# A change to a kernel

A Trainium2 kernel in Tile for eight cores. Each change is traced through the code before it is run; then its result is given, and at the end why.

## The inputs

From the reference program:

~~~python
kernel_name = 'mk_adj_preln_d1_adj_r2_3937d6'
_drawn_inputs = setup_float32
def setup_float32(seed: int=0):
    np.random.seed(seed)
    _w = jnp.asarray
    def _rec_inputs():
        import jax
        import jax.numpy as jnp
        _gk = jax.random.key(0)
        x = 7.22e-05 + 1 * jax.random.normal(jax.random.fold_in(_gk, 1), (8, 2048, 128), jnp.float32)
        _a = jax.random.bernoulli(jax.random.fold_in(_gk, 2), 0.000976562, (2048, 2048))
        _a = jnp.logical_or(_a, jnp.swapaxes(_a, -1, -2))
        _a = jnp.logical_or(_a, jnp.eye(2048, dtype=bool))
        _af = _a.astype(jnp.float32)
        _af = _af * jax.random.uniform(jax.random.fold_in(_gk, 3), (2048, 2048), jnp.float32, 0.05, 0.119748)
        adj = _af
        return (x, adj)
    x, adj = _rec_inputs()
    def _L0_gnn_setup():
        import jax, jax.numpy as jnp
        import numpy as np
        B, N, F_IN, F_OUT = (8, 2048, 128, 128)
        key = jax.random.key(0)
        k1, k2, k3 = jax.random.split(key, 3)
        H = jax.random.normal(k1, (B, N, F_IN), dtype=jnp.float32)
        W = jax.random.normal(k2, (F_IN, F_OUT), dtype=jnp.float32) * (1.0 / np.sqrt(F_IN))
        A = jax.random.normal(k3, (N, N), dtype=jnp.float32) * (1.414 * np.sqrt(2.0 / (N + N)))
        return {'H': H, 'W': W, 'A': A}
    _L0_gnn_all = _L0_gnn_setup()
    _L0_gnn_in = {k: v for k, v in _L0_gnn_all.items() if k in ('W',)}
    del _L0_gnn_all
    return {'x': x, 'adj': adj, 'L0_gnn_W': _L0_gnn_in['W']}
def setup_float32(seed=0):
    import zlib
    import numpy as np
    out = dict(_drawn_inputs(seed))
    spreads = {}
    factors = {}
    for name, (base, spread) in spreads.items():
        noise = np.random.default_rng([zlib.crc32(name.encode()), seed]).standard_normal(out[name].shape)
        drawn = base * np.exp(spread * noise) if base else spread * noise
        out[name] = jnp.asarray(drawn.astype(out[name].dtype))
    for name, factor in factors.items():
        out[name] = (out[name] * factor).astype(out[name].dtype)
    return out
def setup_inputs():
    return {k: jnp.asarray(v).astype(jnp.bfloat16) for k, v in setup_float32(0).items()}
~~~

## The kernel

This version passes the check below.

~~~python
from concourse import bass, mybir
from concourse.libnrt import ArmIdentity, get_dma_mask_from_physical
from concourse.masks import make_identity
F32 = mybir.dt.float32
BF = mybir.dt.bfloat16
ALU = mybir.AluOpType
ACT = mybir.ActivationFunctionType
AX = mybir.AxisListType
ET = mybir.EngineType
B, N, F = 8, 2048, 128
NR = 8
NB = N // NR
T = 16
EPS = 1e-5
N_ARMS = 512
WARM1 = 24
WARM2 = 6
TINY = 1e-37
def input_shard_spec():
    return {"x": (None, ("core_a", "core_b", "hbm"), None)}
def _chip_of(arm):
    base = arm.logical - arm.logical % 8
    first = arm.pa.phys - arm.pa.pnc
    chip = {}
    for k in range(N_ARMS):
        a = ArmIdentity(k, n=N_ARMS)
        if base <= a.logical < base + 8 and a.node_id_4 == arm.node_id_4:
            chip[a.logical - base] = a.pa
    assert len(chip) == 8 and all(p.rid == arm.pa.rid for p in chip.values())
    return chip
def _plan():
    plan = {}
    for k in range(N_ARMS):
        arm = ArmIdentity(k, n=N_ARMS)
        chip = _chip_of(arm)
        masks = {r: get_dma_mask_from_physical(chip[r].phys, chip[0].phys) for r in range(1, NR)}
        plan[arm.logical, arm.node_id_4] = (arm.logical % 8, chip[0], masks)
    return plan
PLAN = _plan()
def kernel(tc, ins, outs):
    nc = tc.nc
    x, adj, W = ins["x"], ins["adj"], ins["L0_gnn_W"]
    out = outs[0]
    from contextlib import ExitStack
    with ExitStack() as st:
        pool = st.enter_context(tc.sbuf_pool(name="sb", bufs=1))
        psp = st.enter_context(tc.psum_pool(name="psp", bufs=8))
        zsp = st.enter_context(tc.sbuf_pool(name="zs", bufs=3))
        def bank():
            return psp.tile([128, 512], F32, name="bank")
        H = [pool.tile([128, T, F], BF, name=f"H{b}") for b in range(B)]
        G = [pool.tile([128, NR, 2 * F], BF, name=f"G{b}") for b in range(B)]
        O = [pool.tile([128, 2 * F], BF, name=f"O{b}") for b in range(B)]
        da = pool.tile([128, T], F32, name="da")
        tcc = st.enter_context(
            tc.collective(
                replica_groups=[list(range(8))],
                shared_outs=[h[:] for h in H] + [g[:] for g in G] + [da[:]],
                sems=20,
            )
        )
        sem_d, sem_lh, sem_lo = tcc.sems[17:20]
        xs = pool.tile([128, B, 2, F], BF, name="xs")
        xf = xs[:].rearrange("p b j f -> p b (j f)")
        xv = x[:, :, :].rearrange("b (p j) f -> p b (j f)", j=2)
        for k in range(2):
            nc.scalar.dma_start(out=xf[:, 2 * k : 2 * k + 2, :], in_=xv[:, 2 * k : 2 * k + 2, :])
        p_sp = nc.sync.partition_id()
        p_dve = nc.vector.partition_id()
        acol = pool.tile([128, T, NB], BF, name="acol")
        arow = [pool.tile([128, N], BF, name=f"arow{i}") for i in range(2)]
        acol_src = adj[:, bass.ds(p_sp * NB, NB)].rearrange("(p t) n -> p t n", t=T)
        for i in range(2):
            nc.sync.dma_start(out=arow[i][:], in_=adj[bass.ds(p_sp * NB + 128 * i, 128), :])
        CUTS = (0, 4, 8, 12, 14, 16)
        for lo, hi in zip(CUTS, CUTS[1:]):
            nc.sync.dma_start(out=acol[:, lo:hi, :], in_=acol_src[:, lo:hi, :])
        nc.sync.dma_start(out=xf[:, 4:8, :], in_=xv[:, 4:8, :])
        w = pool.tile([F, F], BF, name="w")
        nc.sync.dma_start(out=w[:], in_=W[:, :])
        st.enter_context(tc.manual_schedule(engines={ET.DVE, ET.PE, ET.Activation, ET.Pool}))
        ident = pool.tile([128, 128], BF, name="ident")
        make_identity(nc, ident[:])
        ones = pool.tile([128, 128], BF, name="ones")
        nc.vector.memset(ones[:], 1.0)
        junk = pool.tile([128, 256], BF, name="junk")
        nc.vector.memset(junk[:], 0.0)
        def warm(n):
            ps = bank()
            for _ in range(n):
                nc.tensor.matmul(ps[:, 0:NB], ones[:], junk[:], start=True, stop=True)
        epst = pool.tile([128, 1], F32, name="epst")
        nc.vector.memset(epst[:], EPS)
        tiny = pool.tile([128, 1], F32, name="tiny")
        nc.vector.memset(tiny[:], TINY)
        dummy = pool.tile([128, 1], F32, name="dummy")
        nc.scalar.activation(out=dummy[:], in_=epst[:], func=ACT.Sqrt)
        mask = pool.tile([128, 16], F32, name="mask")
        nc.vector.tensor_copy(out=mask[:], in_=ident[:, bass.ds(p_dve * 16, 16)])
        warm(WARM1)
        stt = pool.tile([128, 2 * B, 6], F32, name="stats")
        small = {n: pool.tile([128, 2 * B], F32, name=n) for n in ("ms", "df", "v2", "rs", "nmr")}
        hp = pool.tile([128, B, 2, F], BF, name="hp")
        yn = pool.tile([128, B, 2, F], BF, name="yn")
        def stats(b):
            for j in range(2):
                nc.vector.bn_stats(out=stt[:, 2 * b + j, :], in_=xs[:, b, j, :])
        def moments(b0, b1):
            sl = slice(2 * b0, 2 * b1)
            ms, df, v2, rs, nmr = (small[n][:, sl] for n in ("ms", "df", "v2", "rs", "nmr"))
            q = stt[:, sl, :]
            nc.vector.tensor_tensor(out=df, in0=q[:, :, 1], in1=q[:, :, 4], op=ALU.subtract)
            nc.vector.tensor_tensor(out=v2, in0=q[:, :, 2], in1=q[:, :, 5], op=ALU.add)
            nc.vector.scalar_tensor_tensor(out=df, in0=df, scalar=0.25, in1=df, op0=ALU.mult, op1=ALU.mult)
            nc.vector.tensor_tensor(out=ms, in0=q[:, :, 1], in1=q[:, :, 4], op=ALU.add)
            nc.vector.scalar_tensor_tensor(out=v2, in0=v2, scalar=1.0 / F, in1=df, op0=ALU.mult, op1=ALU.add)
            nc.scalar.activation(out=v2, in_=v2, func=ACT.Sqrt, bias=epst[:])
            nc.vector.reciprocal(out=rs, in_=v2)
            nc.vector.scalar_tensor_tensor(out=nmr, in0=ms, scalar=-0.5, in1=rs, op0=ALU.mult, op1=ALU.mult)
        def norm_act(b):
            for j in range(2):
                k = 2 * b + j
                nc.scalar.activation(
                    out=hp[:, b, j, :], in_=xs[:, b, j, :], func=ACT.Relu,
                    scale=small["rs"][:, k : k + 1], bias=small["nmr"][:, k : k + 1],
                )
        def norm_dve(b0, b1):
            for b in range(b0, b1):
                for j in range(2):
                    k = 2 * b + j
                    nc.vector.tensor_scalar(
                        out=yn[:, b, j, :], in0=xs[:, b, j, :], scalar1=small["rs"][:, k : k + 1],
                        scalar2=small["nmr"][:, k : k + 1], op0=ALU.mult, op1=ALU.add,
                    )
            nc.vector.tensor_scalar(
                out=hp[:, b0:b1, :, :], in0=yn[:, b0:b1, :, :], scalar1=0.0, scalar2=None, op0=ALU.max
            )
        for b in range(4):
            stats(b)
        moments(0, 4)
        norm_dve(0, 2)
        for b in range(2, 4):
            norm_act(b)
        def send_h(b):
            inc = tcc.remote_dma_broadcast_einops(
                H[b][:], hp[:, b, :, :], remote_sem=tcc.sems[b], local_sem=sem_lh,
                repeat="R (q e) j f -> S (R q) (e j) f", sizes={"e": 8, "j": 2},
            )
            tcc.wait_inc(tcc.sems[b], inc, acquire=[H[b][:]])
        send_h(0)
        def half(i):
            return slice(128 * i, 128 * i + 128)
        Sf = pool.tile([128, T * (NB + 1)], BF, name="S")
        S = Sf[:, 0 : T * NB].rearrange("p (t n) -> p t n", n=NB)
        Sdiag = Sf[:, :].rearrange("p (t m) -> p t m", m=NB + 1)[:, :, 0:NB:16]
        banks = [bank() for _ in range(T // 2)]
        def rows(i):
            art = arow[i][:].rearrange("p (m t) -> p m t", t=T)
            for t in range(T):
                c = NB * (t % 2) + 128 * i
                nc.tensor.matmul(
                    banks[t // 2][:, c : c + 128], art[:, :, t], ident[:], start=(i == 0 and t % 2 == 0), stop=False
                )
        def evac(ps, t0, t1, act):
            dst = S[:, t0:t1, :]
            psv = ps.rearrange("p (k n) -> p k n", n=NB)
            if act:
                nc.scalar.activation(out=dst, in_=psv, func=ACT.Relu, scale=0.5)
            else:
                nc.vector.tensor_scalar(out=dst, in0=psv, scalar1=0.5, scalar2=0.0, op0=ALU.mult, op1=ALU.max)
        def cols(c):
            nc.tensor.matmul(banks[c][:], ident[:], acol[:, 2 * c : 2 * c + 2, :], start=False, stop=True)
            if c < T // 2 - 1:
                evac(banks[c][:], 2 * c, 2 * c + 2, c % 2 == 0)
            else:
                for k in range(2):
                    evac(banks[c][:, NB * k : NB * k + NB], 2 * c + k, 2 * c + k + 1, k == 0)
        def degree(c):
            for t in range(2 * c, 2 * c + 2):
                nc.tensor.matmul(dps, ones[:], S[:, t, :], start=(t == 0), stop=(t == T - 1))
        rows(0)
        rows(1)
        dps = bank()[:, 0:NB]
        for c in range(4):
            cols(c)
        degree(0)
        degree(1)
        cols(4)
        cols(5)
        degree(2)
        cols(6)
        degree(3)
        cols(7)
        stats(4)
        stats(5)
        for c in range(4, 8):
            degree(c)
        drec = pool.tile([128, NB], F32, name="drec")
        dsq = pool.tile([128, NB], F32, name="dsq")
        nc.scalar.activation(out=dsq[:], in_=dps, func=ACT.Sqrt, bias=tiny[:])
        dinc = tcc.remote_dma_broadcast_einops(
            da[:], dsq[0:1, :], remote_sem=sem_d, local_sem=sem_lh,
            repeat="R p (q t) -> S (R q p) t", sizes={"t": T, "q": 16},
        )
        tcc.wait_inc(sem_d, dinc, acquire=[da[:]])
        for b in range(1, 4):
            send_h(b)
        warm(WARM2)
        dtm2 = pool.tile([128, T, 16], F32, name="dtm2")
        nc.vector.scalar_tensor_tensor(
            out=dtm2[:], in0=dps.rearrange("p (q t) -> p t q", t=T), scalar=TINY,
            in1=mask[:].unsqueeze(1).to_broadcast([128, T, 16]), op0=ALU.add, op1=ALU.mult,
        )
        nc.vector.tensor_tensor(out=Sdiag, in0=Sdiag, in1=dtm2[:], op=ALU.subtract)
        dl = pool.tile([128, T], F32, name="dl")
        nc.vector.reciprocal(out=dl[:], in_=da[:])
        L = [pool.tile([128, NB], BF, name=f"L{t}") for t in range(T)]
        for t in range(T):
            if t % 3 == 2:
                nc.scalar.activation(out=L[t][:], in_=S[:, t, :], func=ACT.Copy, scale=dl[:, t : t + 1])
            else:
                nc.vector.tensor_scalar(
                    out=L[t][:], in0=S[:, t, :], scalar1=dl[:, t : t + 1], scalar2=None, op0=ALU.mult
                )
        moments(4, 6)
        for b in range(4, 6):
            norm_act(b)
            send_h(b)
        nc.vector.reciprocal(out=drec[:], in_=dsq[:])
        def post(b, z, lo, hi, zs):
            cols_ = slice(2 * lo, 2 * hi)
            nc.vector.scalar_tensor_tensor(
                out=zs[:, cols_], in0=z[:, cols_], scalar=-1.0, in1=drec[:, cols_], op0=ALU.mult, op1=ALU.mult
            )
            y = bank()
            zsv = zs[:, 0 : 2 * hi].rearrange("f (p j) -> f p j", j=2)
            for j in range(2):
                nc.tensor.matmul(y[0:hi, j * F : j * F + F], zsv[:, :, j], w[:], start=True, stop=True)
            nc.vector.scalar_tensor_tensor(
                out=O[b][lo:hi, :], in0=y[lo:hi, 0 : 2 * F], scalar=0.0, in1=xf[lo:hi, b, :],
                op0=ALU.max, op1=ALU.add,
            )
        outv = out[:, :, :].rearrange("b (r p j) f -> b p r (j f)", r=NR, j=2)
        def gather(b, lo, hi, sem, last=False):
            for arm in tc.SwitchCoreId([ET.Pool, ET.SP], n=N_ARMS):
                rank, root, masks = PLAN[arm.logical, arm.node_id_4]
                if rank == 0:
                    nc.sync.dma_start(out=outv[b, lo:hi, 0, :], in_=O[b][lo:hi, :])
                    tcc.wait_inc(sem, sum(m.bit_count() for m in masks.values()), acquire=[G[b][lo:hi, :, :]])
                    nc.sync.dma_start(out=outv[b, lo:hi, 1:, :], in_=G[b][lo:hi, 1:, :])
                else:
                    tcc.remote_dma(
                        G[b][lo:hi, rank, :], O[b][lo:hi, :], remote_sem=sem, local_sem=sem_lo,
                        pid=root.pnc, routing_id=root.rid, dma_engine_mask=masks[rank],
                    )
                    if last:
                        tcc.wait_inc(
                            sem_lo, (B + 1) * masks[rank].bit_count(),
                            acquire_for_writing=[o[:] for o in O], block_collective=True,
                        )
        def zs_tile():
            return zsp.tile([128, NB], BF, name="zs")
        prev = None
        for b in range(B - 1):
            z = bank()
            for t in range(T):
                nc.tensor.matmul(z[:, 0:NB], H[b][:, t, :], L[t][:], start=(t == 0), stop=(t == T - 1))
                if t == 5 and prev is not None:
                    post(b - 1, prev, 0, 128, zs_tile())
                    if b == 1:
                        stats(6)
                        stats(7)
                        moments(6, 8)
                        norm_act(6)
                        norm_act(7)
            if b > 0:
                gather(b - 1, 0, 128, tcc.sems[B + b - 1])
                if b + 5 < B:
                    send_h(b + 5)
            prev = z
        b = B - 1
        zs = zs_tile()
        z = [bank(), bank()]
        for i in range(2):
            for t in range(T):
                nc.tensor.matmul(
                    z[i][:, half(i)], H[b][:, t, :], L[t][:, half(i)], start=(t == 0), stop=(t == T - 1)
                )
                if t == 9:
                    if i == 0:
                        post(b - 1, prev, 0, 128, zs_tile())
                    else:
                        post(b, z[0], 0, 64, zs)
            if i == 0:
                gather(b - 1, 0, 128, tcc.sems[B + b - 1])
        gather(b, 0, 64, tcc.sems[B + b])
        post(b, z[1], 64, 128, zs)
        tcc.wait_inc(
            sem_lh, 9 * nc.gpsimd.remote_dma_broadcast_local_sem_inc,
            acquire_for_writing=[hp[:], dsq[:]], block_collective=True,
        )
        gather(b, 64, 128, tcc.sems[B + b + 1], last=True)
~~~

## The check

Each version is built for the chip and then run in the instruction-level simulator with its race detector on. The run must end, and the outputs must be finite and agree with the reference within bounds. A version can fail by a data race, a semaphore race, a deadlock, NaN or inf, wrong values, a read of memory that it has not written, or a refusal by the build. The simulator fills memory that was never written with NaN and refuses most reads of bytes that still belong to an earlier tile. Tile gives a tile its slot at its first write; tiles of one tag take their slots in the order in which the code first writes them, while other ready work may be reordered; a deadlock over slots is found when the kernel is built.

## Change 1, to the kernel above

~~~diff
--- before.py
+++ after.py
@@ -105,18 +105,32 @@
         def stats(b):
             for j in range(2):
                 nc.vector.bn_stats(out=stt[:, 2 * b + j, :], in_=xs[:, b, j, :])
-        def moments(b0, b1):
+        def moments(b0, b1, eng):
             sl = slice(2 * b0, 2 * b1)
             ms, df, v2, rs, nmr = (small[n][:, sl] for n in ("ms", "df", "v2", "rs", "nmr"))
             q = stt[:, sl, :]
-            nc.vector.tensor_tensor(out=df, in0=q[:, :, 1], in1=q[:, :, 4], op=ALU.subtract)
-            nc.vector.tensor_tensor(out=v2, in0=q[:, :, 2], in1=q[:, :, 5], op=ALU.add)
-            nc.vector.scalar_tensor_tensor(out=df, in0=df, scalar=0.25, in1=df, op0=ALU.mult, op1=ALU.mult)
-            nc.vector.tensor_tensor(out=ms, in0=q[:, :, 1], in1=q[:, :, 4], op=ALU.add)
-            nc.vector.scalar_tensor_tensor(out=v2, in0=v2, scalar=1.0 / F, in1=df, op0=ALU.mult, op1=ALU.add)
-            nc.scalar.activation(out=v2, in_=v2, func=ACT.Sqrt, bias=epst[:])
+            eng.tensor_tensor(out=df, in0=q[:, :, 1], in1=q[:, :, 4], op=ALU.subtract)
+            eng.tensor_tensor(out=v2, in0=q[:, :, 2], in1=q[:, :, 5], op=ALU.add)
+            eng.tensor_tensor(out=df, in0=df, in1=df, op=ALU.mult)
+            eng.tensor_tensor(out=ms, in0=q[:, :, 1], in1=q[:, :, 4], op=ALU.add)
+            if eng is nc.vector:
+                eng.scalar_tensor_tensor(out=v2, in0=v2, scalar=4.0 / F, in1=df, op0=ALU.mult, op1=ALU.add)
+            else:
+                eng.tensor_scalar(out=v2, in0=v2, scalar1=4.0 / F, scalar2=None, op0=ALU.mult)
+                eng.tensor_tensor(out=v2, in0=v2, in1=df, op=ALU.add)
+            nc.scalar.activation(out=v2, in_=v2, func=ACT.Sqrt, bias=epst[:], scale=0.25)
+            return ms, v2, rs, nmr
+        def finish(ms, v2, rs, nmr):
             nc.vector.reciprocal(out=rs, in_=v2)
             nc.vector.scalar_tensor_tensor(out=nmr, in0=ms, scalar=-0.5, in1=rs, op0=ALU.mult, op1=ALU.mult)
+        def norm_pool(b):
+            for j in range(2):
+                k = 2 * b + j
+                nc.gpsimd.tensor_scalar(
+                    out=yn[:, b, j, :], in0=xs[:, b, j, :], scalar1=small["rs"][:, k : k + 1],
+                    scalar2=small["nmr"][:, k : k + 1], op0=ALU.mult, op1=ALU.add,
+                )
+            nc.gpsimd.tensor_scalar(out=hp[:, b, :, :], in0=yn[:, b, :, :], scalar1=0.0, scalar2=None, op0=ALU.max)
         def norm_act(b):
             for j in range(2):
                 k = 2 * b + j
@@ -137,10 +151,9 @@
             )
         for b in range(4):
             stats(b)
-        moments(0, 4)
+        finish(*moments(0, 4, nc.vector))
         norm_dve(0, 2)
-        for b in range(2, 4):
-            norm_act(b)
+        norm_act(2)
         def send_h(b):
             inc = tcc.remote_dma_broadcast_einops(
                 H[b][:], hp[:, b, :, :], remote_sem=tcc.sems[b], local_sem=sem_lh,
@@ -148,15 +161,17 @@
             )
             tcc.wait_inc(tcc.sems[b], inc, acquire=[H[b][:]])
         send_h(0)
+        send_h(1)
+        norm_pool(3)
         def half(i):
             return slice(128 * i, 128 * i + 128)
         Sf = pool.tile([128, T * (NB + 1)], BF, name="S")
         S = Sf[:, 0 : T * NB].rearrange("p (t n) -> p t n", n=NB)
         Sdiag = Sf[:, :].rearrange("p (t m) -> p t m", m=NB + 1)[:, :, 0:NB:16]
         banks = [bank() for _ in range(T // 2)]
-        def rows(i):
+        def rows(i, lo, hi):
             art = arow[i][:].rearrange("p (m t) -> p m t", t=T)
-            for t in range(T):
+            for t in range(lo, hi):
                 c = NB * (t % 2) + 128 * i
                 nc.tensor.matmul(
                     banks[t // 2][:, c : c + 128], art[:, :, t], ident[:], start=(i == 0 and t % 2 == 0), stop=False
@@ -170,19 +185,18 @@
                 nc.vector.tensor_scalar(out=dst, in0=psv, scalar1=0.5, scalar2=0.0, op0=ALU.mult, op1=ALU.max)
         def cols(c):
             nc.tensor.matmul(banks[c][:], ident[:], acol[:, 2 * c : 2 * c + 2, :], start=False, stop=True)
-            if c < T // 2 - 1:
-                evac(banks[c][:], 2 * c, 2 * c + 2, c % 2 == 0)
-            else:
-                for k in range(2):
-                    evac(banks[c][:, NB * k : NB * k + NB], 2 * c + k, 2 * c + k + 1, k == 0)
+            evac(banks[c][:], 2 * c, 2 * c + 2, c % 2 == 0)
         def degree(c):
             for t in range(2 * c, 2 * c + 2):
                 nc.tensor.matmul(dps, ones[:], S[:, t, :], start=(t == 0), stop=(t == T - 1))
-        rows(0)
-        rows(1)
+        rows(0, 0, T)
+        rows(1, 0, 11)
         dps = bank()[:, 0:NB]
-        for c in range(4):
-            cols(c)
+        cols(0)
+        cols(1)
+        rows(1, 11, T)
+        cols(2)
+        cols(3)
         degree(0)
         degree(1)
         cols(4)
@@ -203,8 +217,9 @@
             repeat="R p (q t) -> S (R q p) t", sizes={"t": T, "q": 16},
         )
         tcc.wait_inc(sem_d, dinc, acquire=[da[:]])
-        for b in range(1, 4):
+        for b in range(2, 4):
             send_h(b)
+        late = moments(4, 6, nc.gpsimd)
         warm(WARM2)
         dtm2 = pool.tile([128, T, 16], F32, name="dtm2")
         nc.vector.scalar_tensor_tensor(
@@ -216,16 +231,18 @@
         nc.vector.reciprocal(out=dl[:], in_=da[:])
         L = [pool.tile([128, NB], BF, name=f"L{t}") for t in range(T)]
         for t in range(T):
+            if t == 6:
+                finish(*late)
+                norm_pool(5)
             if t % 3 == 2:
                 nc.scalar.activation(out=L[t][:], in_=S[:, t, :], func=ACT.Copy, scale=dl[:, t : t + 1])
             else:
                 nc.vector.tensor_scalar(
                     out=L[t][:], in0=S[:, t, :], scalar1=dl[:, t : t + 1], scalar2=None, op0=ALU.mult
                 )
-        moments(4, 6)
-        for b in range(4, 6):
-            norm_act(b)
-            send_h(b)
+        norm_act(4)
+        send_h(4)
+        send_h(5)
         nc.vector.reciprocal(out=drec[:], in_=dsq[:])
         def post(b, z, lo, hi, zs):
             cols_ = slice(2 * lo, 2 * hi)
@@ -240,12 +257,12 @@
                 out=O[b][lo:hi, :], in0=y[lo:hi, 0 : 2 * F], scalar=0.0, in1=xf[lo:hi, b, :],
                 op0=ALU.max, op1=ALU.add,
             )
+            nc.scalar.dma_start(out=outv[b, lo:hi, 0, :], in_=O[b][lo:hi, :])
         outv = out[:, :, :].rearrange("b (r p j) f -> b p r (j f)", r=NR, j=2)
         def gather(b, lo, hi, sem, last=False):
             for arm in tc.SwitchCoreId([ET.Pool, ET.SP], n=N_ARMS):
                 rank, root, masks = PLAN[arm.logical, arm.node_id_4]
                 if rank == 0:
-                    nc.sync.dma_start(out=outv[b, lo:hi, 0, :], in_=O[b][lo:hi, :])
                     tcc.wait_inc(sem, sum(m.bit_count() for m in masks.values()), acquire=[G[b][lo:hi, :, :]])
                     nc.sync.dma_start(out=outv[b, lo:hi, 1:, :], in_=G[b][lo:hi, 1:, :])
                 else:
@@ -265,14 +282,15 @@
             z = bank()
             for t in range(T):
                 nc.tensor.matmul(z[:, 0:NB], H[b][:, t, :], L[t][:], start=(t == 0), stop=(t == T - 1))
-                if t == 5 and prev is not None:
+                if t == (15 if b == 1 else 5) and prev is not None:
+                    if b == 2:
+                        norm_act(6)
+                        norm_act(7)
                     post(b - 1, prev, 0, 128, zs_tile())
                     if b == 1:
                         stats(6)
                         stats(7)
-                        moments(6, 8)
-                        norm_act(6)
-                        norm_act(7)
+                        finish(*moments(6, 8, nc.gpsimd))
             if b > 0:
                 gather(b - 1, 0, 128, tcc.sems[B + b - 1])
                 if b + 5 < B:
~~~

### Trace

1. The hunks, in order.
 - `moments` takes an engine, drops the 0.25 factor inside, adds `scale=0.25` to the Sqrt, and returns handles. `finish` holds the reciprocal and `nmr`.
 - `norm_pool(b)` is new on GpSimd: it reads `xs`, `rs`, `nmr`, and writes `yn[:, b]` and `hp[:, b]`.
 - Batch 3 moves from `norm_act` to `norm_pool`, and `send_h(1)` moves up beside `send_h(0)`.
 - `rows` gets bounds: `rows(1, 0, 11)`, then `cols(0)`, `cols(1)`, then `rows(1, 11, T)`. `cols(7)` uses a single evacuation.
 - `send_h(2)` and `send_h(3)` follow the degree broadcast. `late = moments(4, 6, nc.gpsimd)` follows them.
 - `finish(*late)` and `norm_pool(5)` go in at t = 6 of the `L` loop, then `norm_act(4)`, `send_h(4)`, `send_h(5)`.
 - `post` ends in a DMA of `O[b]` to `outv[..., 0, :]` on the Activation queue. The copy under `rank == 0` is removed.
 - The main loop's post for b = 1 moves to t = 15. `norm_act(6)` and `norm_act(7)` move to the iteration b = 2.

2. Moments arithmetic. The old variance was (M2a + M2b)/F + 0.25·df². The new code forms 4(M2a + M2b)/F + df², and the activation computes sqrt(0.25·v2 + eps). The value is the same. On GpSimd the operands are `stt` and `small`, all in SBUF. The Trainium skill's GPSIMD page forbids only PSUM among these memories, and none is touched. `stats(4)` and `stats(5)` are written after `cols(7)`, ahead of `late`. This closes.

3. `norm_pool(3)`: does it find `rs` and `nmr` for k = 6, 7? `finish(*moments(0, 4, nc.vector))` covers columns 0 to 7 and stands earlier. Its `hp[:, 3]` is written before `send_h(3)`. `norm_pool(5)` needs k = 10, 11; `finish(*late)` covers columns 8 to 11 and stands directly above it. `norm_act(4)` uses columns 8, 9 and precedes `send_h(4)`. `hp[:, 1]` is written by `norm_dve(0, 2)` before `send_h(1)`, and `hp[:, 2]` by `norm_act(2)` before `send_h(2)`. The first six batches are all produced ahead of their sends.

4. `rows` and `cols` order. `rows(0, 0, 16)` starts each bank with `start` at even t. `rows(1, 0, 11)` covers t = 0 to 10, thus banks 0 to 4 fully and the even half of bank 5. `cols(0)` and `cols(1)` need banks 0 and 1 only. `rows(1, 11, 16)` finishes banks 5 to 7 before `cols(2)`. No extra `start` clears a partial sum. `cols(7)` evacuates tiles 14 and 15 in one vector operation, since 7 is odd; `degree(7)` follows. The banks hold complete sums.

5. PSUM slots. Eight banks serve the tag, and `dps` still comes after `rows(1, 0, 11)`. The warm-up tile frees early, but eight `banks` plus `dps` exceed eight slots, so `dps` must wait for one of the `banks`. Its first write is `degree(0)`, after `cols(0)` to `cols(3)`, whose evacuation of bank 0 frees a slot. In the main loop at b = 1, `post(0)` now runs after t = 15 with z of b = 0 and of b = 1 live plus `y`: three banks. That is no slot cycle.

6. Semaphore totals. Sends are batches 0 to 7 once each plus the degree row: 9 increments on `sem_lh`, matching `9 * nc.gpsimd.remote_dma_broadcast_local_sem_inc`. `sems[b]` belongs to one batch each. The count of `sem_lo` is 8 gathers plus one extra half, `(B + 1)`. No wait can be met by a different increment from these moves.

7. The DMA added to `post`. All ranks now write `outv[b, lo:hi, 0, :]` in their own `out`, where earlier only rank 0 did. `O[b][lo:hi]` is written by the line above it, and on rank 0 the gather copies only `1:`, so the addresses are disjoint. `outv` is bound before the first call. Whether non-root `out` buffers are separate is not printed. Nothing is decided here.

8. The main loop by hand. b = 0: `prev` is None, so no post; `b > 0` is false, so no gather or send. b = 1: at t = 15, `if b == 2:` is false; `post(0)` runs; then `stats(6)`, `stats(7)` and `finish(*moments(6, 8, nc.gpsimd))`. After the t loop, `gather(0)`, then `if b + 5 < B:` gives 6 < 8, so `send_h(6)` is written. It reads `hp[:, 6, :, :]`.

9. Who has written `hp[:, 6]` by then? `norm_dve(0, 2)` covers 0 and 1, `norm_act` covers 2 and 4, `norm_pool` covers 3 and 5. `norm_act(6)` stands under `if b == 2:` at t = 5, which is the next iteration. Could the scheduler move it ahead of the send? Activation and Pool are both in `manual_schedule`, and dependences follow program order: the write comes after the read, so it is at best held behind the send. No earlier statement fills those bytes.

10. Consequence. The broadcast sends `hp[:, 6]` unwritten, so the bytes are the simulator's NaN fill. They land in `H[6]` on all eight cores, and the matmuls at b = 6 consume them. Batch 7 is safe: `norm_act(7)` runs in iteration b = 2 at t = 5 and `send_h(7)` after that loop.

11. A second effect: `norm_act(6)` writes `hp[:, 6]` while the broadcast may still be reading it. The only printed wait with `acquire_for_writing=[hp[:], dsq[:]]` is at the end of the kernel. Program order on the issuing queue does not show that the DMA has finished reading; the DMA page of the Trainium skill gives the completion semaphore as the ordering available. A data race is therefore also possible, as the sequel of the same misplacement.

12. Weighing. The read of never-written `hp[:, 6]` by `send_h(6)` is certain on every schedule and precedes the overwrite. The race with `norm_act(6)` and the NaN in the batch 6 output follow from it. The forecast is a failure on reading memory never written, with NaN downstream or the race report as the alternative faces of that fault.

Verdict before the run: it reads memory that it has not written, or goes out of bounds (chance of passing: 3 in 100).

### Result

The version read memory that it had not written, or went out of bounds.

~~~text
concourse.bass_interp.WorkerFailure: Worker process crashed during simulation: 1 (exit code 1), 2 (exit code 1), 3 (exit code 1), 4 (exit code 1), 5 (exit code 1), 6 (exit code 1), 7 (exit code 1), 8 (exit code 1)
Worker 1 raised RuntimeError: Attempt to read data for sbuf tensor hp_201 (id: 49) accessed memory that's uninitialized
(The other workers' errors are in this exception's `raised`, and on stderr.)
~~~

## Trying a fix

Steps 8 to 10 found this fault: `hp_201` is `hp`, and its unwritten bytes are `hp[:, 6]`, read by `send_h(6)` at b = 1. The repair must put that send behind the deferred `norm_act(6)`, so it joins `send_h(7)` at the end of b = 2.

~~~diff
--- before.py
+++ after.py
@@ -294,6 +294,7 @@
             if b > 0:
                 gather(b - 1, 0, 128, tcc.sems[B + b - 1])
-                if b + 5 < B:
-                    send_h(b + 5)
+                if b == 2:
+                    send_h(6)
+                    send_h(7)
             prev = z
         b = B - 1
~~~

Both norms stand at t = 5 of b = 2, before both sends, and `H[6]` is first read at b = 6. Each batch is still sent once, so the 9 counts on `sem_lh` hold. No tile is added. What remains is a second fault that the crash hid: the new Activation-queue store of `O[b]` on every core, or the Pool arithmetic. Both look sound in the printed lines, so passing is likely. Chance of passing: 86 in 100.

The patched version passed the check.

The run confirms that sending batch 6 behind its norm is enough for the check; the patched version was not run on a chip. The patch cures the fault, since `hp[:, 6]` is now written before it is sent, and the deferred norms stay in place. It gives up the send of batch 6 at the end of b = 1. Moving only `norm_act(6)` back to b = 1 would be another place to mend; no run tested it.

## Why change 1 failed

A source read that precedes its writer in the code has no earlier write to wait for, so nothing holds the send back for `norm_act(6)`. That rule comes from the code's order and the message.

In the passing kernel `norm_act(6)` and `norm_act(7)` stood at t = 5 of b = 1, ahead of that iteration's send.

By the code's data flow a chip would be harmed too: `H[6]` could be filled from whatever `hp[:, 6]` held, and the batch 6 products would be wrong (not run).

The trace in hindsight. The forecast was right. Steps 8 and 9 decided it: `send_h(6)` in iteration b = 1, `norm_act(6)` in iteration b = 2.

Step 10 does not fit this run where it says "They land in `H[6]` on all eight cores". The message reports the read itself as refused, so the run shows no NaN in `H[6]` or a matmul; step 12's "NaN downstream" falls with it.

The second fault, step 11's overwrite of `hp[:, 6]` during the broadcast, was not shown by a run. The patched version has no such overwrite, since `norm_act(6)` there precedes the send and nothing later writes that slice. Step 7 left the separate `out` buffers open; the patched version keeps that added DMA and passes, which settles it for the simulator only.

To carry over. When a producer moves to a later loop iteration, run the loop by hand and check that each read of what it writes still comes after the write in the code. A send whose index is computed from the loop counter, as in `send_h(b + 5)`, is such a read.
